# A change to a kernel

A Trainium2 kernel in raw Bass. Each change is traced through the code before it is run; then its result is given, and at the end why.

## The inputs

The reference program's inputs, by name, type and shape:

~~~text
L0_attn_u: float32 [2, 2048, 128]
L0_attn_in_proj_w: float32 [642, 128]
L0_attn_conv_w: float32 [384, 4]
L0_attn_conv_b: float32 [384]
L0_attn_conv_w_bw: float32 [384, 4]
L0_attn_conv_b_bw: float32 [384]
L0_attn_dt_bias: float32 [2]
L0_attn_dt_bias_bw: float32 [2]
L0_attn_A_log: float32 [2]
L0_attn_A_b_log: float32 [2]
L0_attn_D: float32 [2]
L0_attn_D_b: float32 [2]
L0_attn_norm_w: float32 [256]
L0_attn_out_proj_w: float32 [128, 256]
L0_ffn_gate_w: float32 [8, 128]
L0_ffn_gate_b: float32 [8]
L0_ffn_expert_bias: float32 [8]
L0_ffn_w1: float32 [8, 128, 512]
L0_ffn_b1: float32 [8, 512]
L0_ffn_w2: float32 [8, 512, 128]
L0_ffn_b2: float32 [8, 128]
L0_c: float32 [2, 128]
L0_wmod: float32 [128, 768]
~~~

## The kernel

This version passes the check below. Parts that the changes do not touch are left out, as marked.

~~~python
from contextlib import ExitStack
import numpy as np
import concourse.bass as bass
from concourse import mybir
F32 = mybir.dt.float32
BF16 = mybir.dt.bfloat16
ALU = mybir.AluOpType
ACT = mybir.ActivationFunctionType
AX_X = mybir.AxisListType.X
P = 128
B, L, DM = 2, 2048, 128
NH, HD, NS = 2, 128, 64
DI = NH * HD
KC = 4
HALO = KC - 1
NE, FF = 8, 512
EPS = 1e-5
TPB = L // P
BT = 4
BLK = BT * P
NBLK = TPB // BT
NG = 3
STEPS = 2 * NBLK
CHUNKS = STEPS * BT
# ... lines 25 to 27 left out
MASKED = -30000.0
# ... lines 29 to 32 left out
def step_of(s):
    return (1, NBLK - 1 - s) if s < NBLK else (0, s - NBLK)
def chunk_of(q):
    return (1, TPB - 1 - q) if q < TPB else (0, q - TPB)
def build(nc, u, w_xbc, w_zdt, conv_w, conv_b, dt_bias, a_log, d_skip, norm_w, w_out, gate_w, gate_b,
          w1, b1, w2, b2, c_t, wmod, out):
    ctx = ExitStack()
    with ctx:
        def sb(name, shape, dt=F32):
            return ctx.enter_context(nc.sbuf_tensor(name, shape, dt))
        def sem(name):
            return ctx.enter_context(nc.semaphore(name))
        bank = [ctx.enter_context(nc.psum_tensor(f"bank{i}", [P, 512], F32)) for i in range(8)]
        wx = sb("wx", [P, NG * P])
        wz = sb("wz", [P, ZW])
        cw = sb("cw", [P, 2, NG, KC])
        cb = sb("cb", [P, 2, NG])
        dtb = sb("dtb", [P, 2 * NH])
# ... lines 51 to 57 stand in the diff
        gb_sum = sb("gb_sum", [P, NE])
# ... lines 59 to 68 stand in the diff
        strict = sb("strict", [P, 2, P])
        negm = sb("negm", [P, 2, 2, P], BF16)
        ones = sb("ones", [P, P])
# ... lines 72 to 76 left out
        xs = sb("xs", [P, B * TPB, DM])
        ids = sb("ids", [P, B * TPB])
        count = sb("count", [P, NE])
        nextrow = sb("nextrow", [P, 2, BT, NE])
        region0 = sb("region0", [P, NE])
# ... lines 82 to 87 stand in the diff
        ve = sb("ve", [P, TPB])
        rstd = sb("rstd", [P, TPB])
        mhalf = sb("mhalf", [P, 2 * TPB])
        dtr = sb("dtr", [P, TPB, NDT])
        NQ = 2 * NH * TPB
        sp = sb("sp", [P, 8, NQ])
        biasb = sb("biasb", [P, 2 * NH, TPB])
# ... lines 95 to 101 stand in the diff
        rt = sb("rt", [P, 2, TPB])
        xn = sb("xn", [P, 4, DM])
# ... lines 104 to 121 stand in the diff
        o1 = acc[:, 2].rearrange("p (j c) -> p j c", j=BT)
        xn2 = es[:, :].rearrange("p a h c -> p (a h) c")
        h2c = ms[:, :].rearrange("p a h c -> p (a h) c")
# ... lines 125 to 159 left out
        s_pfx = sem("s_pfx")
        s_etab = sem("s_etab")
# ... lines 162 to 183 stand in the diff
        s_ysum = sem("s_ysum")
        s_yTm = sem("s_yTm")
# ... lines 186 to 227 left out
        at = [0]
# ... lines 229 to 252 left out
        tok = over(4).bitcast(mybir.dt.int32).rearrange("p (a c) -> p a c", a=4)
        yo1 = over(2 * DM).rearrange("p (a c) -> p a c", a=2)
# ... lines 255 to 261 stand in the diff
            eng.wait_ge(signal, value)
            eng.sem_inc(s_held, 1)
        def phase_end(eng, b, n):
            eng.sem_inc(s_held, 1)
            eng.drain().then_inc(s_phase, 1)
            hold(eng, s_phase, b * 12 + 4 * (n + 1))
        def col(d, h, t):
            c = (d * NH + h) * TPB + t
            return slice(c, c + 1)
# ... lines 271 to 274 left out
        def _(sp_):
            n = 0
            u_rows = u.rearrange("b (t p) d -> p (b t) d", p=P)
            for i in range(2 * B):
# ... lines 279 to 293 left out
            sp_.wait_ge(s_phase, 12 * (B - 1) + 8)
            sp_.dma_start(b1s, b1.partition_broadcast(P)).then_inc(s_wf, 16)
            sp_.wait_ge(s_phase, 12 * B)
            for i in range(2 * BT):
                sp_.wait_ge(s_scat[i], 16 * B * TPB // (2 * BT))
# ... lines 299 to 316 left out
        def _(pool):
            n = [0]
            def link(ins):
                n[0] += 1
                ins.then_inc(s_pool0, 1)
                hold(pool, s_pool0, n[0])
            link(pool.memset(ident[:, :], 0.0))
            link(pool.affine_select(out=ident[:, :], in_=ident[:, :], compare_op=ALU.not_equal, fill=1.0, base=0,
                                    pattern=[[-1, P]], channel_multiplier=1))
            link(pool.tensor_copy(identb[:, :], ident[:, :]))
            link(pool.memset(ones[:, :], 1.0))
            for d in range(2):
                sgn = 1 - 2 * d
                link(pool.affine_select(out=incl[:, d, :], in_=ones[:, :], compare_op=ALU.is_ge, fill=0.0, base=0,
                                        pattern=[[sgn, P]], channel_multiplier=-sgn))
                link(pool.affine_select(out=strict[:, d, :], in_=ones[:, :], compare_op=ALU.is_gt, fill=0.0, base=0,
                                        pattern=[[-sgn, P]], channel_multiplier=sgn))
                for h in range(NH):
                    link(pool.memset(negm[:, d, h, :], 0.0))
                    link(pool.affine_select(out=negm[:, d, h, :], in_=negm[:, d, h, :], compare_op=ALU.is_ge,
                                            fill=MASKED, base=0, pattern=[[sgn, P]], channel_multiplier=-sgn))
            link(pool.memset(mhalf[:, :], -0.5))
            link(pool.iota(rank8[:, :], pattern=[[-1, NE]], base=NE, channel_multiplier=0,
                           allow_small_or_imprecise_dtypes=True))
            link(pool.iota(ids[:, :], pattern=[[P, B * TPB]], base=0, channel_multiplier=1,
                           allow_small_or_imprecise_dtypes=True))
            link(pool.iota(pcol[:, :], pattern=[[0, 1]], base=0, channel_multiplier=1,
                           allow_small_or_imprecise_dtypes=True))
            link(pool.iota(region0[:, :], pattern=[[REGION, NE]], base=0, channel_multiplier=0,
                           allow_small_or_imprecise_dtypes=True))
            link(pool.iota(nextrow[:, 0, 0, :], pattern=[[REGION, NE]], base=0, channel_multiplier=0,
                           allow_small_or_imprecise_dtypes=True))
# ... lines 349 to 354 stand in the diff
                link(pool.tensor_scalar(biasb[:, k, :], biasb[:, k, :], dtb[:, k:k + 1], 1.0, ALU.add, ALU.mult))
            assert n[0] == N_POOL0
            hold(pool, s_dve0, N_DVE0)
            with pool.Fori(0, B) as b:
                hold(pool, s_mv, b * TPB + TPB)
                pool.tensor_scalar(ve[:, :], mv[:, :, 1], EPS, 1.0, ALU.add, ALU.mult).then_inc(s_ve, 1)
                hold(pool, s_ve, b + 1)
                pool.tensor_tensor(rstd[:, :], ve[:, :], mhalf[:, 0:TPB], ALU.pow).then_inc(s_rstd, 1)
                phase_end(pool, b, 0)
                def decay_rows(q):
                    d, t = chunk_of(q)
                    if q >= 2:
                        hold(pool, s_sg, b * CHUNKS + q - 1)
                    for h in range(NH):
# ... lines 369 to 390 stand in the diff
                pool.tensor_tensor(rn[:, :, :], rt[:, :, :], mhalf[:, :].rearrange("p (d t) -> p d t", d=2),
                                   ALU.pow).then_inc(s_rn, 1)
                def scatter(i):
                    hold(pool, s_pos, b * NBLK + i + 1)
                    hold(pool, s_x1r, b * NBLK + i + 1)
# ... lines 396 to 399 left out
                for i in range(NBLK):
                    g, a = b * NBLK + i, i % 2
                    sl = slice(a * BT, (a + 1) * BT)
                    hold(pool, s_mv2, g + 1)
                    pool.tensor_scalar(ve2[:, :], mv2[:, a, :, 1], EPS, 1.0, ALU.add, ALU.mult).then_inc(s_ve2, 1)
                    hold(pool, s_ve2, g + 1)
                    if i >= 2:
                        hold(pool, s_xn2, g - 1)
                    pool.tensor_tensor(rs2[:, a, :], ve2[:, :], mhalf[:, 0:BT], ALU.pow).then_inc(s_rs2, 1)
                    hold(pool, s_h2a, g + 1)
                    pool.tensor_tensor(rows[:, sl, 0:DM], rows[:, sl, 0:DM],
                                       row[:, b, 3, :].unsqueeze(1).broadcast_to([P, BT, DM]), ALU.add).then_inc(s_h2, 1)
# ... lines 412 to 453 left out
        def _(act):
            act.wait_ge(s_load, NLOAD)
            act.activation(csil[:, :], ct_in[:, :], ACT.Silu).then_inc(s_act0, 1)
            act.activation(ab[:, :, 0], alog[:, :], ACT.Exp).then_inc(s_act0, 1)
            act.wait_ge(s_dve0, N_DVE0)
            with act.Fori(0, B) as b:
                def modulate(i):
                    hold(act, s_xT, b * TPB + 4 * i + 4)
                    if i >= 2:
                        hold(act, s_zmm, b * TPB + 4 * (i - 1))
                    act.activation(hT[:, i % 2, :], bank[i % 2][:, :], ACT.Identity,
                                   bias=modc[:, 0, bass.ds(b, 1)], scale=modc[:, 1, bass.ds(b, 1)]).then_inc(s_hT, 1)
                modulate(0)
                for i in range(NBLK):
                    if i + 1 < NBLK:
                        modulate(i + 1)
                    for j in range(BT):
# ... lines 471 to 473 left out
                        act.activation(zs[:, t, :], pz[:, 0:DI], ACT.Silu)
                        act.activation(dtr[:, t, :], pz[:, DI:ZW], ACT.Identity).then_inc(s_z, 1)
                act.wait_ge(s_spe, b * 4 + 1)
                act.activation(sp[:, 2, :], sp[:, 1, :], ACT.Exp, scale=-1.0).then_inc(s_spe, 1)
# ... lines 478 to 512 stand in the diff
                    if q >= 2:
# ... lines 514 to 529 stand in the diff
                    if q >= 1:
                        act.wait_ge(s_sq, b * CHUNKS + q)
# ... lines 532 to 538 stand in the diff
                for q in range(CHUNKS):
                    s, j = q // BT, q % BT
                    if q + 1 < CHUNKS:
                        tokens_major(q + 1)
# ... lines 543 to 551 stand in the diff
                squares(CHUNKS - 1)
                phase_end(act, b, 1)
                hold(act, s_rn, b + 1)
                def forward(i):
                    if i >= 1:
                        act.wait_ge(s_ysum, b * NBLK + i)
                    for j in range(BT):
                        t = BT * i + j
                        last = act.activation(y1[:, j, :], yz[:, 0, t, :], ACT.Copy, scale=rn[:, 0, t:t + 1])
                    last.then_inc(s_y1, 1)
                def out_T(i):
# ... lines 563 to 565 left out
                    for k in range(2):
                        last = act.activation(yT[:, 2 * k:2 * k + 2, :], bank[k][:, :].rearrange("p (j c) -> p j c", j=2),
                                              ACT.Copy)
# ... lines 569 to 572 left out
                for i in range(NBLK):
# ... lines 574 to 581 left out
                    act.activation(h2c, bank[4 + i % 2][:, :].rearrange("p (j c) -> p j c", j=BT), ACT.Copy).then_inc(s_h2c, 1)
                phase_end(act, b, 2)
            def rows_T(s, a, first):
# ... lines 585 to 587 left out
                act.activation(hTs[:, a, :], bank[a][:, 0:P], ACT.Copy).then_inc(s_eTc, 1)
# ... lines 589 to 607 left out
        def _(pe):
            pe.wait_ge(s_pool0, N_POOL0)
# ... lines 610 to 618 left out
            with pe.Fori(0, B) as b:
                def turn(i):
                    for j in range(BT):
# ... lines 622 to 625 left out
                        pe.transpose(bank[i % 2][:, j * P:(j + 1) * P], xn[:, n % 4, :], ident[:, :]).then_inc(s_xT, 1)
                turn(0)
                for i in range(NBLK):
# ... lines 629 to 631 left out
                    for g in range(NG):
                        if i >= 1:
                            pe.wait_ge(s_raw, b * NBLK * NG + NG * (i - 1) + g + 1)
# ... lines 635 to 640 left out
                        pe.matmul(bank[5 + n % 3][:, 0:ZW], hT[:, i % 2, j * P:(j + 1) * P], wz[:, :],
                                  start=True, stop=True).then_inc(s_zmm, 1)
# ... lines 643 to 652 stand in the diff
                    s, j = q // BT, q % BT
# ... lines 654 to 669 stand in the diff
                    for h in range(NH):
                        last = pe.matmul(sg[:, h * P:(h + 1) * P], lseg[:, q % 2, h, :], incl[:, d, :],
                                         start=False, stop=True, skip_group_check=True)
# ... lines 673 to 699 stand in the diff
                        prepare(q + 1)
                    scan(q)
                phase_end(pe, b, 1)
                def y_turn(i):
# ... lines 704 to 706 left out
                    for j in range(BT):
                        for h in range(NH):
                            c0 = (j % 2) * DI + h * P
                            last = pe.transpose(bank[j // 2][:, c0:c0 + P], ysum[:, j, h * P:(h + 1) * P], ident[:, :])
# ... lines 711 to 720 left out
                def ranks(i):
                    pe.wait_ge(s_hot, b * NBLK + i + 1)
                    bk = bank[6 + i % 2]
                    W = BT * NE
                    hv = hot[:, i % 2].rearrange("p j e -> p (j e)")
                    pe.matmul(bk[:, W:2 * W], strict[:, 1, :], hv, start=True, stop=True)
                    pe.matmul(bk[:, 2 * W:3 * W], ones[:, :], hv, start=True, stop=True).then_inc(s_rank, 1)
# ... lines 728 to 754 left out
            def turn_rows(s, a, k, rk, first):
# ... lines 756 to 758 left out
                pe.transpose(bank[a][:, 0:P], rh[:, k, :], ident[:, :]).then_inc(s_eT, 1)
# ... lines 760 to 809 left out
        def _(dve):
            dve.wait_ge(s_act0, 2)
            dve.wait_ge(s_load, NLOAD)
            dve.wait_ge(s_pool0, N_POOL0)
            n0 = [0]
            def link0(ins):
                n0[0] += 1
                ins.then_inc(s_dve0, 1)
                dve.wait_ge(s_dve0, n0[0])
            for b in range(B):
                last = dve.tensor_scalar(csil_bc[:, b, :], ones[:, :], csil[:, b:b + 1], None, ALU.mult)
# ... lines 821 to 826 stand in the diff
                last = dve.tensor_scalar(ab[:, k, :], ones[:, 0:TPB], sp[:, 0, k:k + 1], None, ALU.mult)
            for g in range(NG):
                dve.memset(raw[:, g, 0:HALO], 0.0)
                dve.memset(raw[:, g, HALO + L:HALO + L + HALO], 0.0)
            link0(dve.memset(st[:, 0, :], 0.0))
            dve.wait_ge(s_pe0, 1)
            dve.tensor_copy(modc[:, 0, :], bank[0][:, 0:B])
            link0(dve.tensor_scalar(modc[:, 1, :], bank[0][:, B:2 * B], 1.0, None, ALU.add))
            for b in range(B):
# ... lines 836 to 838 left out
            for b in range(B):
                last = dve.tensor_scalar(row[:, b, 4, :], row[:, b, 4, :], 1.0, None, ALU.add)
            link0(last)
            for b in range(B):
                g2 = row[:, b, 2:6:3, :]
                link0(dve.tensor_scalar(gtmp[:, b], g2, -1.0, None, ALU.mult))
                link0(dve.tensor_tensor(gtmp[:, b], gtmp[:, b], g2, ALU.max))
                link0(dve.tensor_scalar(gtmp[:, b], gtmp[:, b], 0.25, None, ALU.max))
                link0(dve.tensor_scalar(g2, g2, 0.0, 2.0, ALU.is_ge, ALU.mult))
            for b in range(B):
# ... lines 849 to 853 left out
            with dve.Fori(0, B) as b:
# ... lines 855 to 860 left out
                def normed(i):
                    for j in range(BT):
# ... lines 863 to 865 left out
                        dve.tensor_scalar(xn[:, n % 4, :], xs[:, b * TPB + t, :], mv[:, t, 0:1], rstd[:, t:t + 1],
                                          ALU.subtract, ALU.mult).then_inc(s_xn, 1)
                normed(0)
                for i in range(NBLK):
# ... lines 870 to 872 left out
                    for g in range(NG):
                        dve.wait_ge(s_rawmm, b * NBLK * NG + NG * i + g + 1)
                        dve.tensor_copy(raw[:, g, HALO + k * BLK:HALO + (k + 1) * BLK], bank[2 + g][:, :]).then_inc(s_raw, 1)
                NL = 7
                cnt = [0]
                def link(ins):
                    cnt[0] += 1
                    ins.then_inc(s_dve, 1)
                    dve.wait_ge(s_dve, b * NL + cnt[0])
# ... lines 882 to 888 left out
                dve.tensor_tensor(sp[:, 1, :], sp[:, 0, :], sp[:, 5, :], ALU.max).then_inc(s_spe, 1)
                dve.wait_ge(s_spe, b * 4 + 2)
                dve.tensor_scalar(sp[:, 3, :], sp[:, 2, :], 1.0, None, ALU.add).then_inc(s_spe, 1)
                dve.wait_ge(s_spe, b * 4 + 4)
                link(dve.tensor_scalar(sp[:, 5, :], sp[:, 3, :], -1.0, None, ALU.add))
                link(dve.tensor_scalar(sp[:, 6, :], sp[:, 5, :], 0.0, None, ALU.is_equal))
                link(dve.tensor_tensor(sp[:, 5, :], sp[:, 5, :], sp[:, 6, :], ALU.add))
                dve.reciprocal(sp[:, 7, :], sp[:, 5, :])
                dve.tensor_tensor(sp[:, 4, :], sp[:, 4, :], sp[:, 2, :], ALU.mult)
                link(dve.tensor_tensor(sp[:, 6, :], sp[:, 6, :], sp[:, 2, :], ALU.mult))
                dve.tensor_tensor(sp[:, 4, :], sp[:, 4, :], sp[:, 7, :], ALU.mult)
                link(dve.tensor_scalar(sp[:, 0, :], sp[:, 0, :], 0.0, None, ALU.max))
                assert cnt[0] == NL
                dve.tensor_tensor(sp[:, 4, :], sp[:, 4, :], sp[:, 6, :], ALU.add).then_inc(s_wB, 1)
                dve.wait_ge(s_wB, b * 4 + 1)
                dve.tensor_tensor(dtv[:, :], sp[:, 4, :], sp[:, 0, :], ALU.add).then_inc(s_wB, 1)
# ... lines 905 to 964 stand in the diff
                phase_end(dve, b, 1)
                dve.wait_ge(s_rn, b + 1)
                def both(i):
# ... lines 968 to 970 left out
                    for j in range(BT):
                        t = BT * i + j
                        last = dve.scalar_tensor_tensor(out=ysum[:, j, :], in0=yz[:, 1, t, :], scalar=rn[:, 1, t:t + 1],
                                                        in1=y1[:, j, :], op0=ALU.mult, op1=ALU.add)
                    last.then_inc(s_ysum, 1)
                def step(g, ins, n):
                    ins.then_inc(s_rt_dve, 1)
# ... lines 978 to 992 left out
                def place(i):
                    g, a = b * NBLK + i, i % 2
                    W = BT * NE
# ... lines 996 to 1003 left out
                    dve.tensor_tensor(pos[:, :, :], rank, nextrow[:, a, :, :], ALU.add).then_inc(s_routed, 1)
# ... lines 1005 to 1013 left out
                for i in range(NBLK):
# ... lines 1015 to 1019 left out
                    dve.tensor_tensor(o1, bank[2 + a][:, :].rearrange("p (j c) -> p j c", j=BT),
                                      row[:, b, 2, :].unsqueeze(1).broadcast_to([P, BT, DM]), ALU.mult).then_inc(s_o1, 1)
# ... lines 1022 to 1025 left out
                    dve.tensor_tensor(rows[:, sl, DM:2 * DM], xs[:, bass.ds(BT * g, BT), :], o1, ALU.add).then_inc(s_x1r, 1)
# ... lines 1027 to 1042 left out
                    dve.tensor_tensor(rows[:, sl, 0:DM], xn2, row[:, b, 4, :].unsqueeze(1).broadcast_to([P, BT, DM]),
                                      ALU.mult).then_inc(s_h2a, 1)
# ... lines 1045 to 1048 left out
            def tab(ins):
                nt[0] += 1
                ins.then_inc(s_tab, 1)
                dve.wait_ge(s_tab, 2 + nt[0])
            dve.wait_ge(s_tab, 2)
            dve.tensor_tensor(count[:, :], nextrow[:, 0, 0, :], region0[:, :], ALU.subtract).then_inc(s_gd, 1)
# ... lines 1055 to 1078 left out
            dve.tensor_tensor(gdiff, row[:, 1, 5, :], row[:, 0, 5, :], ALU.subtract).then_inc(s_gd, 1)
            dve.wait_ge(s_gd, 2)
            dve.wait_ge(s_wf, 64)
            def bias1(s, a, first):
# ... lines 1083 to 1086 left out
                dve.tensor_tensor(hb[:, a, :], bank[2 + a][:, :], b1s[:, bass.ds(e, 1), :].rearrange("p a f -> p (a f)"),
                                  ALU.add).then_inc(s_hb, 1)
            def combine(s, a, k, rk, first, put16):
# ... lines 1090 to 1094 left out
                dve.tensor_tensor(yo1[:, a, :], bank[6 + a][:, 0:DM], b2s[:, bass.ds(e, 1), :].rearrange("p a c -> p (a c)"),
                                  ALU.add).then_inc(s_yo1, 1)
                dve.wait_ge(s_flag, s + 1)
                dve.scalar_tensor_tensor(out=gsel[:, a, :], in0=gdiff, scalar=flag[:, a, :],
                                         in1=row[:, 0, 5, :], op0=ALU.mult, op1=ALU.add).then_inc(s_gs, 1)
                dve.wait_ge(s_yo1, s + 1)
                dve.wait_ge(s_gs, s + 1)
                dve.tensor_tensor(yo2[:, a, :], yo1[:, a, :], gsel[:, a, :], ALU.mult).then_inc(s_yo2, 1)
# ... lines 1103 to 1105 left out
                dve.tensor_tensor(ob[:, k, :], yo2[:, a, :], xr[:, bass.ds(s, 1), 0:DM].rearrange("p a c -> p (a c)"),
                                  ALU.add).then_inc(s_ob, 1)
# ... lines 1108 to 1165 left out
~~~

## The check

Each version is built for the chip and then run in the instruction-level simulator with its race detector on. The run must end, and the outputs must be finite and agree with the reference within bounds. A version can fail by a data race, a semaphore race, a deadlock, NaN or inf, wrong values, a read of memory that it has not written, or a refusal by the build. The simulator fills memory that was never written with NaN and refuses most reads of bytes that still belong to an earlier tile.

## Change 1, to the kernel above

~~~diff
--- before.py
+++ after.py
@@ -51,7 +51,6 @@
         alog = sb("alog", [P, 2 * NH])
         dsk = sb("dsk", [P, 2 * NH])
         nw = sb("nw", [P, NH])
-        wo = sb("wo", [P, NH, DM])
         won = sb("won", [P, NH, DM])
         gw = sb("gw", [P, NE])
         gbias = sb("gbias", [P, 2, NE])
@@ -59,10 +58,8 @@
         ct_in = sb("ct_in", [P, B])
         csil = sb("csil", [P, B])
         csil_bc = sb("csil_bc", [P, B, P])
-        wm = sb("wm", [P, 6 * DM])
         modc = sb("modc", [P, 2, B])
         row = sb("row", [P, B, 6, DM])
-        gtmp = sb("gtmp", [P, B, 2, DM])
         ident = sb("ident", [P, P])
         identb = sb("identb", [P, P], BF16)
         incl = sb("incl", [P, 2, P])
@@ -82,6 +79,10 @@
         ARENA = sb("arena", [P, 2 * TPB * DI + NG * (L + 2 * HALO)])
         yz = ARENA[:, 0:2 * TPB * DI].rearrange("p (d t c) -> p d t c", d=2, t=TPB)
         raw = ARENA[:, 2 * TPB * DI:].rearrange("p (g c) -> p g c", g=NG)
+        wm = ARENA[:, 0:6 * DM]
+        wo = ARENA[:, 6 * DM:8 * DM].rearrange("p (h c) -> p h c", h=NH)
+        gtmp = ARENA[:, 8 * DM:12 * DM].rearrange("p (b k c) -> p b k c", b=B, k=2)
+        erow = ARENA[0:3 * NH * TPB, 12 * DM:12 * DM + 5 * P].rearrange("p (k c) -> p k c", k=5)
         zs = sb("zs", [P, TPB, DI])
         stat = sb("stat", [P, TPB, 6])
         mv = sb("mv", [P, TPB, 2])
@@ -95,7 +96,7 @@
         ab = sb("ab", [P, 2 * NH, TPB])
         dtv = sb("dtv", [P, NQ])
         av = sb("av", [P, NQ])
-        etab = sb("etab", [P, 3, NQ])
+        etab = sb("etab", [P, 2, NQ])
         wB = sb("wB", [P, NQ])
         ssq = sb("ssq", [P, 2, TPB])
         rn = sb("rn", [P, 2, TPB])
@@ -104,18 +105,24 @@
         hT = sb("hT", [P, 2, BLK])
         acc = sb("acc", [P, NG, BLK])
         cx = sb("cx", [P, 2, NH, BLK])
-        bT = sb("bT", [NS, 2, BLK])
-        cT = sb("cT", [NS, 2, BLK])
+        bc = sb("bc", [P, 2, BLK])
+        cc = sb("cc", [P, 2, BLK])
+        cs = sb("cs", [P, 2, P])
         lseg = sb("lseg", [P, 2, NH, P])
         xt = sb("xt", [P, 2, DI])
         bs = sb("bs", [P, 2, NH, NS])
         es = sb("es", [P, 2, NH, P])
         ms = sb("ms", [P, 2, NH, P])
-        st = sb("st", [NS, 2, DI])
-        us = sb("us", [P, 2, DI])
+        st = sb("st", [P, 2, HD])
+        etot = sb("etot", [P, 2, TPB])
+        e0rep = sb("e0rep", [P, 2, 3, NH * TPB])
+        eparts = sb("eparts", [3 * NH * TPB, 2, P], BF16)
+        esplit = sb("esplit", [3 * NH * TPB, 3, P], BF16)
+        pick = sb("pick", [3 * NH * TPB, TPB, P], BF16)
         ws = sb("ws", [P, 2, DI])
         vs = sb("vs", [P, 2, DI])
         junk = sb("junk", [P, DI])
+        prod = sb("prod", [P, BLK])
         y1 = cx[:, 0].rearrange("p g c -> p (g c)").rearrange("p (j c) -> p j c", j=BT)
         ysum = cx[:, 1].rearrange("p g c -> p (g c)").rearrange("p (j c) -> p j c", j=BT)
         yT = acc[:, 0:2].rearrange("p g c -> p (g c)").rearrange("p (j c) -> p j c", j=BT)
@@ -162,22 +169,28 @@
         s_wB = sem("s_wB")
         s_tap0 = sem("s_tap0")
         s_tap = sem("s_tap")
-        s_silu = sem("s_silu")
+        s_tapb = sem("s_tapb")
+        s_prod = sem("s_prod")
+        s_th = sem("s_th")
+        s_gx1 = sem("s_gx1")
+        s_gx = sem("s_gx")
+        s_bc = sem("s_bc")
+        s_cc = sem("s_cc")
+        s_sn = sem("s_sn")
+        s_rep = sem("s_rep")
+        s_erow = sem("s_erow")
+        s_split = sem("s_split")
         s_L = sem("s_L")
         s_tx = sem("s_tx")
         s_sg = sem("s_sg")
         s_ys = sem("s_ys")
-        s_yo = sem("s_yo")
         s_xt = sem("s_xt")
         s_e = sem("s_e")
-        s_u = sem("s_u")
         s_m = sem("s_m")
         s_S = sem("s_S")
         s_v = sem("s_v")
         s_yz = sem("s_yz")
         s_sq = sem("s_sq")
-        s_w = sem("s_w")
-        s_wu = sem("s_wu")
         s_rt = sem("s_rt")
         s_rn = sem("s_rn")
         s_y1 = sem("s_y1")
@@ -255,7 +268,7 @@
         yo2 = over(2 * DM).rearrange("p (a c) -> p a c", a=2)
         ob = over(4 * DM).rearrange("p (a c) -> p a c", a=4)
         routed = nc.dram_tensor("routed_rows", (NE * REGION + P, ROW), F32, kind="Internal").ap()
-        N_POOL0 = 11 + 2 * (2 + 2 * NH) + 2 + 2 * 2 * NH
+        N_POOL0 = 20 + 2 * (2 + 2 * NH) + 2 + 2 * 2 * NH
         N_DVE0 = 15
         s_held = sem("s_held")
         def hold(eng, signal, value):
@@ -349,6 +362,13 @@
             link(pool.memset(padrow[:, :], 0.0))
             link(pool.memset(padrow[:, 2 * DM:2 * DM + 1], float(NTOK)))
             link(pool.memset(rows[:, :, 2 * DM:], 0.0))
+            W = NH * TPB
+            for c in range(3):
+                pv = pick[c * W:(c + 1) * W, :, :].rearrange("k t (h n) -> k t h n", h=NH)
+                link(pool.memset(pick[c * W:(c + 1) * W, :, :], 0.0))
+                for h in range(NH):
+                    link(pool.affine_select(out=pv[:, :, h, :], in_=pv[:, :, h, :], compare_op=ALU.not_equal, fill=1.0,
+                                            base=-h * TPB, pattern=[[-1, TPB], [0, NS]], channel_multiplier=1))
             hold(pool, s_load, NLOAD)
             for k in range(2 * NH):
                 link(pool.memset(biasb[:, k, :], 0.0))
@@ -369,22 +389,42 @@
                         last = pool.tensor_scalar(lseg[:, q % 2, h, :], strict[:, d, :],
                                                   av[:, col(d, h, t)], 1.0, ALU.mult, ALU.mult)
                     last.then_inc(s_L, 1)
+                def taps_bc(s, k):
+                    d, blk = step_of(s)
+                    c0 = HALO + blk * BLK + (k - HALO) * (1 - 2 * d)
+                    done = b * STEPS * HALO + HALO * s + HALO - 1 - k
+                    hold(pool, s_tapb, done)
+                    pool.tensor_scalar(prod[:, :], raw[:, NH, c0:c0 + BLK], cw[:, d, NH, k:k + 1], 1.0,
+                                       ALU.mult, ALU.mult).then_inc(s_prod, 1)
+                    if k == HALO - 1:
+                        hold(pool, s_tap0, b * STEPS * NG + s * NG + NG)
+                    hold(pool, s_prod, done + 1)
+                    pool.tensor_tensor(acc[:, NH, :], acc[:, NH, :], prod[:, :], ALU.add).then_inc(s_tapb, 1)
+                def gate_x(s):
+                    for g in range(NH):
+                        hold(pool, s_th, b * STEPS * NG + s * NG + g + 1)
+                        pool.tensor_scalar(cx[:, s % 2, g, :], cx[:, s % 2, g, :], 1.0, 1.0,
+                                           ALU.add, ALU.mult).then_inc(s_gx1, 1)
+                    for g in range(NH):
+                        hold(pool, s_gx1, b * STEPS * NH + s * NH + g + 1)
+                        pool.tensor_tensor(cx[:, s % 2, g, :], cx[:, s % 2, g, :], acc[:, g, :],
+                                           ALU.mult).then_inc(s_gx, 1)
+                for k in (2, 1, 0):
+                    taps_bc(0, k)
+                gate_x(0)
+                taps_bc(1, 2)
                 decay_rows(0)
                 decay_rows(1)
                 for q in range(CHUNKS):
-                    d, t = chunk_of(q)
+                    s, j = q // BT, q % BT
                     if q + 2 < CHUNKS:
                         decay_rows(q + 2)
-                    hold(pool, s_xt, b * CHUNKS + q + 1)
-                    if q >= 2:
-                        hold(pool, s_v, b * CHUNKS + q - 1)
-                    for h in range(NH):
-                        last = pool.tensor_scalar(ws[:, q % 2, h * HD:(h + 1) * HD], xt[:, q % 2, h * HD:(h + 1) * HD],
-                                                  dsk[:, d * NH + h:d * NH + h + 1], 1.0, ALU.mult, ALU.mult)
-                    last.then_inc(s_w, 1)
-                    hold(pool, s_w, b * CHUNKS + q + 1)
-                    hold(pool, s_u, b * CHUNKS + q + 1)
-                    pool.tensor_tensor(ws[:, q % 2, :], ws[:, q % 2, :], us[:, q % 2, :], ALU.add).then_inc(s_wu, 1)
+                    if j < 2 and s + 1 < STEPS:
+                        taps_bc(s + 1, 1 - j)
+                    if j == 2 and s + 1 < STEPS:
+                        gate_x(s + 1)
+                    if j == 3 and s + 2 < STEPS:
+                        taps_bc(s + 2, 2)
                 phase_end(pool, b, 1)
                 pool.tensor_scalar(rt[:, :, :], ssq[:, :, :], 1.0 / DI, EPS, ALU.mult, ALU.add).then_inc(s_rt, 1)
                 hold(pool, s_rt, b + 1)
@@ -478,35 +518,45 @@
                 act.wait_ge(s_spe, b * 4 + 3)
                 act.activation(sp[:, 4, :], sp[:, 3, :], ACT.Ln).then_inc(s_spe, 1)
                 act.wait_ge(s_pfx, b + 1)
-                act.activation(etab[:, :, :], bank[5][:, 0:3 * NQ].rearrange("p (k c) -> p k c", k=3),
+                act.activation(etab[:, :, :], bank[5][:, 0:2 * NQ].rearrange("p (k c) -> p k c", k=2), ACT.Exp)
+                act.activation(etot[:, :, :], bank[5][:, 2 * NQ:2 * NQ + 2 * TPB].rearrange("p (d t) -> p d t", d=2),
                                ACT.Exp).then_inc(s_etab, 1)
                 phase_end(act, b, 0)
                 def tap0(s):
                     d, k = step_of(s)
                     if s >= 1:
-                        act.wait_ge(s_silu, b * STEPS + s)
+                        act.wait_ge(s_gx, b * STEPS * NH + NH * s)
+                        act.wait_ge(s_bc, b * STEPS + s)
                     for g in range(NG):
                         act.activation(acc[:, g, :], raw[:, g, HALO + k * BLK:HALO + (k + 1) * BLK], ACT.Identity,
                                        bias=cb[:, d, g:g + 1], scale=cw[:, d, g, KC - 1:KC]).then_inc(s_tap0, 1)
-                def silu(s):
-                    act.wait_ge(s_tap, b * STEPS * 9 + 9 * (s + 1))
+                def tanhs(s):
                     if s >= 2:
-                        act.wait_ge(s_tx, b * CHUNKS + BT * (s - 1))
-                        act.wait_ge(s_yo, b * CHUNKS + BT * (s - 1))
+                        act.wait_ge(s_sg, b * CHUNKS + BT * (s - 1))
+                    act.wait_ge(s_tap, b * STEPS * 6 + 6 * (s + 1))
                     for g in range(NH):
-                        act.activation(cx[:, s % 2, g, :], acc[:, g, :], ACT.Silu)
-                    act.activation(bT[:, s % 2, :], acc[0:NS, NH, :], ACT.Silu)
-                    act.activation(cT[:, s % 2, :], acc[NS:2 * NS, NH, :], ACT.Silu).then_inc(s_silu, 1)
+                        act.activation(cx[:, s % 2, g, :], acc[:, g, :], ACT.Tanh).then_inc(s_th, 1)
+                    act.wait_ge(s_tapb, b * STEPS * 3 + 3 * (s + 1))
+                    act.activation(bc[:, s % 2, :], acc[:, NH, :], ACT.Tanh).then_inc(s_th, 1)
+                def two_c(s):
+                    act.wait_ge(s_bc, b * STEPS + s + 1)
+                    if s >= 2:
+                        act.wait_ge(s_m, b * CHUNKS + BT * (s - 1))
+                    act.activation(cc[0:NS, s % 2, :], bc[NS:2 * NS, s % 2, :], ACT.Copy)
+                    act.activation(cc[NS:2 * NS, s % 2, :], bc[NS:2 * NS, s % 2, :], ACT.Copy).then_inc(s_cc, 1)
                 def tokens_major(q):
                     d, t = chunk_of(q)
                     tx = bank[q % 2]
                     act.wait_ge(s_tx, b * CHUNKS + q + 1)
                     if q >= 2:
                         act.wait_ge(s_ys, b * CHUNKS + q - 1)
-                        act.wait_ge(s_w, b * CHUNKS + q - 1)
+                        act.wait_ge(s_v, b * CHUNKS + q - 1)
                     act.activation(xt[:, q % 2, :], tx[:, 0:DI], ACT.Copy)
                     for h in range(NH):
-                        last = act.activation(bs[:, q % 2, h, :], tx[:, DI:DI + NS], ACT.Copy, scale=wB[:, col(d, h, t)])
+                        act.activation(bs[:, q % 2, h, :], tx[:, DI:DI + NS], ACT.Copy, scale=wB[:, col(d, h, t)])
+                    for h in range(NH):
+                        last = act.activation(ws[:, q % 2, h * HD:(h + 1) * HD], tx[:, h * HD:(h + 1) * HD], ACT.Copy,
+                                              scale=dsk[:, d * NH + h:d * NH + h + 1])
                     last.then_inc(s_xt, 1)
                 def decays(q):
                     act.wait_ge(s_sg, b * CHUNKS + q + 1)
@@ -514,16 +564,6 @@
                         act.wait_ge(s_m, b * CHUNKS + q - 1)
                     act.activation(es[:, q % 2, :, :], bank[2 + q % 2][:, 0:DI].rearrange("p (h i) -> p h i", h=NH),
                                    ACT.Exp).then_inc(s_e, 1)
-                def carried(q):
-                    d, t = chunk_of(q)
-                    act.wait_ge(s_yo, b * CHUNKS + q + 1)
-                    if q >= 2:
-                        act.wait_ge(s_wu, b * CHUNKS + q - 1)
-                    for h in range(NH):
-                        last = act.activation(us[:, q % 2, h * HD:(h + 1) * HD],
-                                              bank[6 + q % 2][:, h * HD:(h + 1) * HD], ACT.Copy,
-                                              scale=etab[:, 0, col(d, h, t)])
-                    last.then_inc(s_u, 1)
                 def squares(q):
                     d, t = chunk_of(q)
                     act.wait_ge(s_yz, b * CHUNKS + q + 1)
@@ -532,7 +572,8 @@
                     act.activation(junk[:, :], yz[:, d, t, :], ACT.Square,
                                    accum_out=ssq[:, d, t:t + 1]).then_inc(s_sq, 1)
                 tap0(0)
-                silu(0)
+                tanhs(0)
+                two_c(0)
                 tap0(1)
                 tokens_major(0)
                 decays(0)
@@ -543,9 +584,10 @@
                         decays(q + 1)
                     if q >= 2:
                         squares(q - 2)
-                    carried(q)
+                    if j == 1 and s + 1 < STEPS:
+                        tanhs(s + 1)
                     if j == 2 and s + 1 < STEPS:
-                        silu(s + 1)
+                        two_c(s + 1)
                         if s + 2 < STEPS:
                             tap0(s + 2)
                 squares(CHUNKS - 2)
@@ -643,10 +685,19 @@
                 pe.wait_ge(s_a, b + 1)
                 W = NH * TPB
                 for d in range(2):
-                    for k, m in enumerate((incl[:, d, :], strict[:, d, :], ones[:, :])):
-                        last = pe.matmul(bank[5][:, k * NQ + d * W:k * NQ + (d + 1) * W], m, av[:, d * W:(d + 1) * W],
+                    for k, m in enumerate((incl[:, d, :], strict[:, d, :])):
+                        pe.matmul(bank[5][:, k * NQ + d * W:k * NQ + (d + 1) * W], m, av[:, d * W:(d + 1) * W],
+                                  start=True, stop=True)
+                    for h in range(NH):
+                        last = pe.matmul(bank[5][h * NS:(h + 1) * NS, 2 * NQ + d * TPB:2 * NQ + (d + 1) * TPB],
+                                         ones[:, 0:NS], av[:, d * W + h * TPB:d * W + (h + 1) * TPB],
                                          start=True, stop=True)
                 last.then_inc(s_pfx, 1)
+                pe.wait_ge(s_rep, b + 1)
+                for d in range(2):
+                    last = pe.transpose(bank[6][0:3 * W, d * P:(d + 1) * P], e0rep[:, d].rearrange("p c k -> p (c k)"),
+                                        ident[:, :])
+                last.then_inc(s_erow, 1)
                 phase_end(pe, b, 0)
                 def prepare(q):
                     d, t = chunk_of(q)
@@ -654,16 +705,18 @@
                     c0 = (t % BT) * P
                     tx, sg = bank[q % 2], bank[2 + q % 2]
                     if j == 0:
-                        pe.wait_ge(s_silu, b * STEPS + s + 1)
+                        pe.wait_ge(s_gx, b * STEPS * NH + NH * (s + 1))
+                        pe.wait_ge(s_cc, b * STEPS + s + 1)
                     if q >= 2:
                         pe.wait_ge(s_xt, b * CHUNKS + q - 1)
                     for h in range(NH):
                         pe.transpose(tx[:, h * HD:(h + 1) * HD], cx[:, s % 2, h, c0:c0 + P], ident[:, :])
-                    pe.transpose(tx[:, DI:DI + NS], bT[:, s % 2, c0:c0 + P], ident[0:NS, 0:NS]).then_inc(s_tx, 1)
+                    pe.transpose(tx[:, DI:DI + NS], bc[0:NS, s % 2, c0:c0 + P], ident[0:NS, 0:NS]).then_inc(s_tx, 1)
                     if q >= 2:
                         pe.wait_ge(s_m, b * CHUNKS + q - 1)
-                    pe.matmul(sg[:, DI:DI + P], bT[:, s % 2, c0:c0 + P], cT[:, s % 2, c0:c0 + P],
+                    pe.matmul(sg[:, DI:DI + P], bc[0:NS, s % 2, c0:c0 + P], cc[0:NS, s % 2, c0:c0 + P],
                               start=True, stop=True)
+                    pe.matmul(sg[:, DI + P:DI + 2 * P], pick[:, t, :], eparts[:, d, :], start=True, stop=True)
                     pe.matmul(sg[:, 0:DI], identb[:, :], negm[:, d, :, :].rearrange("p h i -> p (h i)"),
                               start=True, stop=False, skip_group_check=True)
                     pe.wait_ge(s_L, b * CHUNKS + q + 1)
@@ -673,27 +726,27 @@
                     last.then_inc(s_sg, 1)
                 def scan(q):
                     d, t = chunk_of(q)
-                    s = q // BT
-                    c0 = (t % BT) * P
-                    ys, yo = bank[4 + q % 2], bank[6 + q % 2]
+                    ys, sn = bank[4 + q % 2], bank[6 + q % 2]
                     pe.wait_ge(s_xt, b * CHUNKS + q + 1)
+                    if q >= 2:
+                        pe.wait_ge(s_S, b * CHUNKS + q - 1)
+                    if q % TPB != TPB - 1:
+                        for h in range(NH):
+                            last = pe.matmul(sn[h * NS:(h + 1) * NS, 0:HD], bs[:, q % 2, h, :],
+                                             xt[:, q % 2, h * HD:(h + 1) * HD], start=True, stop=True)
+                        last.then_inc(s_sn, 1)
                     pe.wait_ge(s_m, b * CHUNKS + q + 1)
                     if q >= 2:
                         pe.wait_ge(s_v, b * CHUNKS + q - 1)
                     for h in range(NH):
-                        last = pe.matmul(ys[:, h * HD:(h + 1) * HD], ms[:, q % 2, h, :], xt[:, q % 2, h * HD:(h + 1) * HD],
-                                         start=True, stop=True)
-                    if q % TPB != TPB - 1:
-                        for h in range(NH):
-                            last = pe.matmul(ys[0:NS, DI + h * HD:DI + (h + 1) * HD], bs[:, q % 2, h, :],
-                                             xt[:, q % 2, h * HD:(h + 1) * HD], start=True, stop=True)
+                        pe.matmul(ys[:, h * HD:(h + 1) * HD], ms[:, q % 2, h, :], xt[:, q % 2, h * HD:(h + 1) * HD],
+                                  start=(h == 0), stop=False, skip_group_check=True)
+                        if h == 0 and q >= 1:
+                            pe.wait_ge(s_S, b * CHUNKS + q)
+                        last = pe.matmul(ys[:, h * HD:(h + 1) * HD], cs[h * NS:(h + 1) * NS, q % 2, :],
+                                         st[h * NS:(h + 1) * NS, q % 2, :], start=False, stop=True,
+                                         skip_group_check=True)
                     last.then_inc(s_ys, 1)
-                    if q >= 2:
-                        pe.wait_ge(s_u, b * CHUNKS + q - 1)
-                    if q >= 1:
-                        pe.wait_ge(s_S, b * CHUNKS + q)
-                    pe.matmul(yo[:, 0:DI], cT[:, s % 2, c0:c0 + P], st[:, q % 2, :], start=True,
-                              stop=True).then_inc(s_yo, 1)
                 prepare(0)
                 for q in range(CHUNKS):
                     if q + 1 < CHUNKS:
@@ -821,6 +874,8 @@
             link0(last)
             for h in range(NH):
                 dve.tensor_scalar(won[:, h, :], wo[:, h, :], nw[:, h:h + 1], None, ALU.mult)
+            dve.tensor_scalar(cw[:, :, :, :], cw[:, :, :, :], 0.5, None, ALU.mult)
+            dve.tensor_scalar(cb[:, :, :], cb[:, :, :], 0.5, None, ALU.mult)
             dve.tensor_tensor(gb_sum[:, :], gbias[:, 0, :], gbias[:, 1, :], ALU.add)
             link0(dve.tensor_scalar(sp[:, 0, 0:2 * NH], ab[:, :, 0], -1.0, None, ALU.mult))
             for k in range(2 * NH):
@@ -905,60 +960,86 @@
                 dve.wait_ge(s_wB, b * 4 + 2)
                 dve.tensor_tensor(av[:, :], dtv[:, :], ab[:, :, :].rearrange("p k t -> p (k t)"), ALU.mult).then_inc(s_a, 1)
                 dve.wait_ge(s_etab, b + 1)
+                for c in range(3):
+                    last = dve.tensor_copy(e0rep[:, :, c, :], etab[:, 0, :].rearrange("p (d k) -> p d k", d=2))
+                last.then_inc(s_rep, 1)
                 dve.tensor_tensor(wB[:, :], etab[:, 1, :], dtv[:, :], ALU.mult).then_inc(s_wB, 2)
+                dve.wait_ge(s_erow, b + 1)
+                W = NH * TPB
+                def split(ins, n):
+                    ins.then_inc(s_split, 1)
+                    dve.wait_ge(s_split, b * 10 + n)
+                for d in range(2):
+                    er = erow[:, :, :]
+                    split(dve.tensor_copy(er[:, 0, :], bank[6][0:3 * W, d * P:(d + 1) * P]), 5 * d + 1)
+                    split(dve.tensor_copy(esplit[:, 0, :], er[:, 0, :]), 5 * d + 2)
+                    split(dve.tensor_tensor(er[:, 1, :], er[:, 0, :], esplit[:, 0, :], ALU.subtract), 5 * d + 3)
+                    split(dve.tensor_copy(esplit[:, 1, :], er[:, 1, :]), 5 * d + 4)
+                    dve.tensor_copy(eparts[0:W, d, :], esplit[0:W, 0, :])
+                    dve.tensor_copy(eparts[W:2 * W, d, :], esplit[W:2 * W, 1, :])
+                    split(dve.tensor_tensor(er[:, 2, :], er[:, 1, :], esplit[:, 1, :], ALU.subtract), 5 * d + 5)
+                    dve.tensor_copy(eparts[2 * W:3 * W, d, :], er[2 * W:3 * W, 2, :])
                 phase_end(dve, b, 0)
                 def taps(s, k):
                     d, blk = step_of(s)
                     off = (k - HALO) * (1 - 2 * d)
                     n = HALO - 1 - k
                     c0 = HALO + blk * BLK + off
-                    for g in range(NG):
+                    for g in range(NH):
                         if n == 0:
                             dve.wait_ge(s_tap0, b * STEPS * NG + s * NG + g + 1)
                         else:
-                            dve.wait_ge(s_tap, b * STEPS * 9 + 9 * s + 3 * (n - 1) + g + 1)
+                            dve.wait_ge(s_tap, b * STEPS * 6 + 6 * s + 2 * (n - 1) + g + 1)
                         dve.scalar_tensor_tensor(out=acc[:, g, :], in0=raw[:, g, c0:c0 + BLK],
                                                  scalar=cw[:, d, g, k:k + 1], in1=acc[:, g, :],
                                                  op0=ALU.mult, op1=ALU.add).then_inc(s_tap, 1)
+                def gate_bc(s):
+                    dve.wait_ge(s_th, b * STEPS * NG + NG * (s + 1))
+                    dve.scalar_tensor_tensor(out=bc[:, s % 2, :], in0=bc[:, s % 2, :], scalar=1.0, in1=acc[:, NH, :],
+                                             op0=ALU.add, op1=ALU.mult).then_inc(s_bc, 1)
                 def mix(q):
                     d, t = chunk_of(q)
+                    sg = bank[2 + q % 2]
+                    c0 = (t % BT) * P
                     dve.wait_ge(s_e, b * CHUNKS + q + 1)
                     if q >= 2:
                         dve.wait_ge(s_ys, b * CHUNKS + q - 1)
                     for h in range(NH):
-                        last = dve.scalar_tensor_tensor(out=ms[:, q % 2, h, :], in0=es[:, q % 2, h, :],
-                                                        scalar=dtv[:, col(d, h, t)], in1=bank[2 + q % 2][:, DI:DI + P],
-                                                        op0=ALU.mult, op1=ALU.mult)
-                    last.then_inc(s_m, 1)
+                        dve.scalar_tensor_tensor(out=ms[:, q % 2, h, :], in0=es[:, q % 2, h, :],
+                                                 scalar=dtv[:, col(d, h, t)], in1=sg[:, DI:DI + P],
+                                                 op0=ALU.mult, op1=ALU.mult)
+                    dve.tensor_tensor(cs[:, q % 2, :], cc[:, (q // BT) % 2, c0:c0 + P], sg[:, DI + P:DI + 2 * P],
+                                      ALU.mult).then_inc(s_m, 1)
                 def carry(q):
                     d, t = chunk_of(q)
                     if q >= 1:
-                        dve.wait_ge(s_yo, b * CHUNKS + q)
+                        dve.wait_ge(s_ys, b * CHUNKS + q)
+                        dve.wait_ge(s_S, b * CHUNKS + q)
                     if q % TPB == TPB - 1:
                         dve.memset(st[:, (q + 1) % 2, :], 0.0).then_inc(s_S, 1)
                         return
-                    for h in range(NH):
-                        cs = slice(h * HD, (h + 1) * HD)
-                        last = dve.scalar_tensor_tensor(out=st[:, (q + 1) % 2, cs], in0=st[:, q % 2, cs],
-                                                        scalar=etab[0:NS, 2, col(d, h, t)],
-                                                        in1=bank[4 + q % 2][0:NS, DI + h * HD:DI + (h + 1) * HD],
-                                                        op0=ALU.mult, op1=ALU.add)
-                    last.then_inc(s_S, 1)
+                    dve.wait_ge(s_sn, b * (CHUNKS - 2) + q + 1 - q // TPB)
+                    dve.scalar_tensor_tensor(out=st[:, (q + 1) % 2, :], in0=st[:, q % 2, :], scalar=etot[:, d, t:t + 1],
+                                             in1=bank[6 + q % 2][:, 0:HD], op0=ALU.mult, op1=ALU.add).then_inc(s_S, 1)
                 for k in (2, 1, 0):
                     taps(0, k)
+                gate_bc(0)
+                taps(1, 2)
                 mix(0)
                 for q in range(CHUNKS):
                     d, t = chunk_of(q)
                     s, j = q // BT, q % BT
-                    if j < 3 and s + 1 < STEPS:
-                        taps(s + 1, 2 - j)
                     if q + 1 < CHUNKS:
                         mix(q + 1)
+                    carry(q)
+                    if j < 2 and s + 1 < STEPS:
+                        taps(s + 1, 1 - j)
+                    if j == 2 and s + 1 < STEPS:
+                        gate_bc(s + 1)
+                    if j == 3 and s + 2 < STEPS:
+                        taps(s + 2, 2)
+                    dve.wait_ge(s_xt, b * CHUNKS + q + 1)
                     dve.wait_ge(s_ys, b * CHUNKS + q + 1)
-                    if q >= 1:
-                        dve.wait_ge(s_S, b * CHUNKS + q)
-                    carry(q)
-                    dve.wait_ge(s_wu, b * CHUNKS + q + 1)
                     dve.tensor_tensor(vs[:, q % 2, :], bank[4 + q % 2][:, 0:DI], ws[:, q % 2, :], ALU.add).then_inc(s_v, 1)
                     dve.wait_ge(s_v, b * CHUNKS + q + 1)
                     dve.tensor_tensor(yz[:, d, t, :], vs[:, q % 2, :], zs[:, t, :], ALU.mult).then_inc(s_yz, 1)
~~~

### Trace

1. The hunks in diff order.
   - `wo`, `wm` and `gtmp` leave their own tensors and become `ARENA` views, with a new view `erow`.
   - `etab` shrinks to 2 planes. `bc`, `cc`, `cs`, `etot`, `e0rep`, `eparts`, `esplit`, `pick` and `prod` are new. `st` becomes [P,2,HD], and `us`, `bT`, `cT` go.
   - Eleven semaphores are added, and `s_silu`, `s_yo`, `s_u`, `s_w`, `s_wu` go. The leading term of `N_POOL0` goes from 11 to 20.
   - Pool: `pick` setup, `taps_bc`, `gate_x`; the ws work goes.
   - ACT: `etot`, `tanhs`, `two_c`, ws inside `tokens_major`; `carried` goes.
   - PE: half-column totals in bank 5, transposes into bank 6, a `pick` matmul into banks 2/3, state products in banks 6/7, the carried term accumulated in banks 4/5.
   - DVE: halved `cw`/`cb`, `e0rep`, the splits, two-group taps, `gate_bc`, `cs`, a new `carry`, a reordered loop.

2. Space per partition. Added: cs 1024, etot 128, e0rep 768, eparts 512, esplit 768, pick 4096, prod 2048 = 9344 bytes. Removed: wo 1024, wm 3072, gtmp 2048, etab 256, half of st 1024, us 2048 = 9472. bc/cc replace bT/cT at equal size. The net is −128 bytes, so space is no concern.

3. Do the aliases clash? wm is columns 0–767, wo 768–1023, gtmp 1024–1535, erow 1536–2175. All lie in yz (0–8191), below raw. The printed first write of yz is in phase 1, behind `phase_end(.., b, 0)`. In trip b=1, erow is written in phase 0, after phase 2 of b=0 ended its yz reads. The load lines are left out, but the names still denote distinct bytes.

4. `N_POOL0`: 3 memsets + 3·2 selects = 9, and 11+9 = 20. No `link0` is added, so 15 holds. The select yields p − 16h − t, and `pv[:, :, h, :]` is [32,16,64], matching its pattern. Starts are 0, 32, 64. This relies on p counting from the operand's own first partition; the Trainium skill does not say. The printed lines give no sign of the contrary, and a small risk stays.

5. Does halving keep the convolution right? With acc = x/2, (tanh(acc)+1)·acc = silu(x). `gate_x` adds 1 then multiplies by acc; `gate_bc` does both at once. `cw`/`cb` are halved once, outside `Fori`, after `s_load`; users come after the phase barrier. Values agree.

6. Phase 0 tables. Bank 5 columns 0–127 hold two prefixes. Columns 128–159 get totals, partitions 0–63 for h=0 and 64–127 for h=1, which fits `etot[:, d, t]`. Bank 6 was a zmm bank; PE reaches it only after `s_rep`, which follows `s_etab`, posted by ACT after all its zmm reads. The transposes put [96,128] in columns 0–255.

7. Splits, d=0: values 1..5, each waited; d=1: 6..10; trip b=1 starts from 10. Partitions 0–31 get the first bf16 part, 32–63 the second, 64–95 the third, from aligned starts. Could d=1 overwrite `esplit[:, 0]` before the eparts copy reads it? The copy precedes split 5 on VectorE's strict FIFO, and split 5 is waited. The final copy is followed by the drain in `phase_end`. The pick matmul sums the three parts of row (h,t), giving e0 on all 64 rows of head h.

8. Banks 2/3. Columns 256–383 hold B·C, 384–511 the pick result, 0–255 the mask plus decay. The identb start clears bits over the bank, not data, as the Trainium skill's PSUM page states; only columns 0–255 accumulate afterwards. Reuse waits `s_m` ≥ q−1, now posted by the cs product, the last DVE reader. ACT reads before `s_e`, DVE after.

9. Banks 4/5. h=0 ms starts and clears the bank; cs h=0 adds; h=1 ms has start=False on clear bits and overwrites; cs h=1 adds. The row tile 0–63 and the row tile 64–127 products have a full-array matmul between them and target different columns. The TensorE page says matmuls start and end in program order, and the full-height product sits between the two tiles. This closes without a visible conflict.

10. Banks 6/7 and st. scan(q) waits `s_S` ≥ q−1, so carry(q−2) has read the bank. `s_sn`: q=0 waits 1, q=14 waits 15, q=15 none, q=16 waits 16, q=30 waits 30; b adds 30, equal to CHUNKS−2. carry(q) writes st[(q+1)%2] after `s_ys` ≥ q, meaning scan(q−1) ended; scan(q) waits `s_S` ≥ q. At q=15 the memset targets st[0]; its read by scan(14) is covered by `s_ys` ≥ 15.

11. Other reused buffers. cs waits `s_ys` ≥ q−1. ws is rewritten after `s_v` ≥ q−1 and read after `s_xt`. cc for step s waits `s_m` ≥ 4(s−1), covering PE and DVE. cx and bc wait `s_sg` ≥ 4(s−1), covering the transposes and B·C. tap0(s) waits `s_gx` ≥ 2s and `s_bc` ≥ s, so both gates have read acc. prod: for s=0, k=2,1,0 give done 0,1,2, each product waiting for the former add. DVE reads cc without waiting `s_cc`; is that open? PE waited `s_cc`, then `s_sg`, `s_e`, so the chain closes.

12. Does the new order lock? Prologue: tap0(0), taps on DVE and Pool, tanhs(0), both gates, two_c(0), tap0(1), then taps(1,2) on both and decay_rows(0). Middle step s=3, q=12..15: at j=0, 1 the taps k=1, 0 of step 4 are issued. ACT runs decays(14) before tanhs(4), so DVE mix(14) and the j=1 taps are served; Pool needs only `s_sg` ≥ 14. At j=2 DVE gate_bc(4) precedes vs(14), Pool runs gate_x(4), then two_c(4) and tap0(5). At j=3 PE prepare(16) finds gx 10 and cc 5. carry(q) needs only scan(q−1) and the early `s_sn`, which PE issues before needing `s_S` ≥ q. ACT's `s_v` ≥ q is met by vs(q−1), one iteration behind.

13. Last steps: s=6 gates step 7 and issues no tap0(8); in step 7 no taps remain. Totals per batch are tap 48, tapb 24, th 24, gx 16, bc 8, matching the b multipliers.

14. Legality. Each DVE operation has at most one PSUM tensor, Pool touches none, and paired SBUF inputs start together. cs/st halves share start 64. Each new semaphore has one posting engine.

15. No fault follows from the printed lines. The riskiest access is the st/bank 4 accumulation, closed by `pe.wait_ge(s_S, b * CHUNKS + q)` and the h=0 start flag. The select index base and left-out uses of moved names leave some doubt. The forecast is a pass.

Verdict before the run: it passes the check (chance of passing: 81 in 100).

### Result

The version failed with a data race.

~~~text
PsumBankConflict: PSUM bank conflict (core 0): PE WRITE(bank4) and the earlier PE WRITE(bank4) both use PSUM bank 4, partitions 0-31, and nothing orders them: the earlier instruction is PE instruction #80 and engine PE is only synchronized with PE instructions through #68. PSUM collision: two Tensor Engine matmuls from different row tiles (stationary operands at SBUF partitions 0 and 64, tiling mode 64x128) write the same PSUM bank quadrant (partitions 0-127 and 0-127) without ordering. The PE array runs different row tiles of one tiling mode concurrently; on trn2 this is NRT error 1004 (PSUM_COLLISION) at 4 or more fp32 columns per matmul and silently wrong sums at 1-2 columns.
Prior Instruction I-2665 :  PE Matmult out=[dt.float32@bank4_set:[[512, 128], [1, 128]]] in=[dt.float32@st_set:[[256, 64], [1, 128]], dt.float32@cs_set:[[256, 64], [1, 128]]] start_tensor_calc=False stop_tensor_calc=True tile_size=(64, 128) tile_position=(0, 0) 
Current Instruction I-2667 :  PE Matmult out=[dt.float32@bank4_set+128:[[512, 128], [1, 128]]] in=[dt.float32@st_set+16384:[[256, 64], [1, 128]], dt.float32@cs_set+16384:[[256, 64], [1, 128]]] start_tensor_calc=False stop_tensor_calc=True tile_size=(64, 128) tile_position=(64, 0)  update:S[s_ys]++1
~~~

## Trying a fix

The message names two matmuls into bank4. The earlier, I-2665 at tile_position (0, 0), multiplies `cs` and `st` partitions 0-63 for h=0; the current, I-2667 at (64, 0), multiplies partitions 64-127 for h=1 and posts `s_ys`. Both write all 128 partitions of the bank. In `scan`, only the h=1 `ms` product stands between them, and PE is synchronized only through #68, short of #80. Step 9 took that full-height product and queue order for enough; different columns do not help either. The added `cs`/`st` matmul with `h * NS` rows set this off. One repair is to make PE await the completion of the first tile. One semaphore keeps the accumulation in place. Other banks' partial-height writes use row start 0 only, or are column tiles.

~~~diff
--- before.py
+++ after.py
@@ -178,4 +178,5 @@
         s_cc = sem("s_cc")
         s_sn = sem("s_sn")
+        s_half0 = sem("s_half0")
         s_rep = sem("s_rep")
         s_erow = sem("s_erow")
@@ -742,4 +743,6 @@
                         pe.matmul(ys[:, h * HD:(h + 1) * HD], ms[:, q % 2, h, :], xt[:, q % 2, h * HD:(h + 1) * HD],
                                   start=(h == 0), stop=False, skip_group_check=True)
+                        if h == 1:
+                            pe.wait_ge(s_half0, b * CHUNKS + q + 1)
                         if h == 0 and q >= 1:
                             pe.wait_ge(s_S, b * CHUNKS + q)
@@ -747,4 +750,6 @@
                                          st[h * NS:(h + 1) * NS, q % 2, :], start=False, stop=True,
                                          skip_group_check=True)
+                        if h == 0:
+                            last.then_inc(s_half0, 1)
                     last.then_inc(s_ys, 1)
                 prepare(0)
~~~

Each scan posts `s_half0` once, on the h=0 carried product, and waits for b * CHUNKS + q + 1 before the h=1 one, so the two row tiles no longer overlap. The bank's next use, two chunks later, already waits `s_v`, which follows `s_ys`. The wait needs only an earlier PE instruction, so it adds no deadlock. The change adds one semaphore and no space. A later fault hidden behind this early stop is the main remaining risk. Chance of passing: 82 in 100.

The patched version passed the check.

The run confirms that a wait on the first tile's completion ends the reported conflict; the patched version was not run on a chip. The patch cures the fault: `s_half0` supplies the missing order and the rest of the change stays. It gives up any overlap across the wait before the second `cs` product, for one more semaphore. The printed lines show no second place to mend.

## Why change 1 failed

The deciding rule is in the message and on the Trainium skill's PSUM page: different row tiles may not access one bank and quadrant at the same time, and software must order them. Before the change, one `cT`/`st` product with row start 0 covered `yo[:, 0:DI]` for both heads, in a bank of its own.

On a chip, overlapping row tiles are measured to give error 1004 at this width. Whether the full-height matmul in between keeps these two apart stays open (not run).

The trace in hindsight. Step 9 reached the exact pair and closed it wrongly: "The row tile 0–63 and the row tile 64–127 products have a full-array matmul between them and target different columns." Different columns protect nothing, since the PSUM page's rule is by bank and quadrant. The full-array matmul was assumed to be a separator. The TensorE page says that matmuls start and end in program order, yet it shows row tiles running at once with starts about 4 ns apart, so ordered ends do not mean no overlap.

The step should have looked for a wait between the two `cs` products. The one wait in that loop, on `s_S`, stands before head 0's product. Step 15 names it as what closes the access, but it orders the write of `st` by DVE before PE's read, not one row tile before the other. In the patched version `s_half0` fills that place.

The doubt in step 4 about the select's index base came to nothing: the patched version passed with `pick` unchanged.

To carry over. When a change slices a matmul's contraction operands at different start partitions, check that no two such row tiles of one tiling mode write the same PSUM bank and quadrant without a wait or an explicit drain between them. Neither disjoint columns nor PE program order with a full-height matmul between them satisfies the checker.
